# A change to a kernel

A Trainium2 kernel in raw Bass. Each change is traced through the code before it is run; then its result is given, and at the end why.

## The reference

~~~python
import numpy as np
import jax
import jax.numpy as jnp
def _softmax(x, axis=-1):
    return jax.nn.softmax(x, axis=axis)
def _gelu(x):
    return jax.nn.gelu(x, approximate=True)
def _silu(x):
    return jax.nn.silu(x)
def _sigmoid(x):
    return jax.nn.sigmoid(x)
def _layernorm(x, axis=-1, eps=1e-05):
    m = jnp.mean(x, axis=axis, keepdims=True)
    v = jnp.var(x, axis=axis, keepdims=True)
    return (x - m) / jnp.sqrt(v + eps)
def _scatter_add(tgt, idx, src, axis=0):
    return tgt.at[idx].add(src)
def _segment_sum(src, seg, n):
    return jax.ops.segment_sum(src, seg, n)
kernel_name = 'mk_adj_resnorm_d1_adj_r2_5c7c2e'
def setup_inputs(seed: int=0):
    np.random.seed(seed)
    _w = jnp.asarray
    def _rec_inputs():
        import jax
        import jax.numpy as jnp
        _gk = jax.random.key(seed)
        x = 7.22e-05 + 1 * jax.random.normal(jax.random.fold_in(_gk, 1), (1354, 512), jnp.float32)
        _a = jax.random.bernoulli(jax.random.fold_in(_gk, 2), 0.0014771, (1354, 1354))
        _a = jnp.logical_or(_a, jnp.swapaxes(_a, -1, -2))
        _a = jnp.logical_or(_a, jnp.eye(1354, dtype=bool))
        _af = _a.astype(jnp.float32)
        _d = jnp.maximum(_af.sum(-1), 1.0) ** (-0.5)
        _af = _af * _d[..., :, None] * _d[..., None, :]
        adj = _af
        return (x, adj)
    x, adj = _rec_inputs()
    def _L0_gnn_setup():
        import jax, jax.numpy as jnp
        import numpy as np
        N = 4096
        D = 512
        def adjacent_mat(adj):
            adj = adj + jnp.eye(adj.shape[0], dtype=adj.dtype)
            deg = jnp.sum(adj, axis=1)
            dinv = jnp.where(deg > 0, deg ** (-0.5), 0.0).astype(adj.dtype)
            return dinv[:, None] * adj * dinv[None, :]
        key = jax.random.key(seed)
        k1, k2 = jax.random.split(key)
        x = jax.random.normal(k1, (N, D), dtype=jnp.float32)
        Coefficient2 = 1e-08 * jnp.ones((N, N), dtype=jnp.float32)
        A = jax.random.uniform(k2, (N, N), dtype=jnp.float32)
        return {'x': x, 'Coefficient2': Coefficient2, 'A': A}
    _L0_gnn_all = _L0_gnn_setup()
    _L0_gnn_in = {k: v for k, v in _L0_gnn_all.items() if k in ()}
    del _L0_gnn_all
    return {'x': x, 'adj': adj}
def reference(x, adj):
    import jax
    import jax.numpy as jnp
    def _L0_gnn_ref(x, Coefficient2, A):
        import jax, jax.numpy as jnp
        import numpy as np
        N = 4096
        D = 512
        def adjacent_mat(adj):
            adj = adj + jnp.eye(adj.shape[0], dtype=adj.dtype)
            deg = jnp.sum(adj, axis=1)
            dinv = jnp.where(deg > 0, deg ** (-0.5), 0.0).astype(adj.dtype)
            return dinv[:, None] * adj * dinv[None, :]
        A_c = jax.lax.stop_gradient(A)
        adj = adjacent_mat((A_c + A_c.T) * 0.5)
        y = Coefficient2 @ adj
        y = y @ x
        return y
    x = _layernorm(x + _L0_gnn_ref(x, adj, adj), axis=-1)
    return x
_drawn_inputs = setup_inputs
def setup_inputs(seed=0):
    import zlib
    import numpy as np
    out = dict(_drawn_inputs(seed))
    spreads = {}
    factors = {}
    for name, (base, spread) in spreads.items():
        noise = np.random.default_rng([zlib.crc32(name.encode()), seed]).standard_normal(out[name].shape)
        drawn = base * np.exp(spread * noise) if base else spread * noise
        out[name] = jnp.asarray(drawn.astype(out[name].dtype))
    for name, factor in factors.items():
        out[name] = (out[name] * factor).astype(out[name].dtype)
    return out
~~~

## The kernel

This version passes the check below.

~~~python
import concourse.bass as bass
from concourse import mybir
from contextlib import ExitStack
def gcn_residual_layernorm_kernel(nc: bass.Bass, x: bass.AP, adj: bass.AP, adjt: bass.AP, out: bass.AP):
    fp32 = mybir.dt.float32
    f32r = mybir.dt.float32r
    ALU = mybir.AluOpType
    ACT = mybir.ActivationFunctionType
    P = 128
    N, D = x.shape
    NT = (N + P - 1) // P
    FULL = NT - 1
    T = FULL
    TAIL = N - FULL * P
    G1 = 8
    SW = G1 * P
    RW = N - SW
    EPS = 1e-5
    BIG = 1e38
    NRING = 8
    NOWN = 2
    NX = 5
    NSLOT = 3
    HW2 = 768
    TW = 1376
    SPLIT = 64
    KH = FULL // 2
    DUP1 = 48
    DUP2 = TAIL - DUP1
    WARM, WARM2 = 12, 10
    LOADS = [0, 1, 2, 3, 4, 5, 6, 7, T, 8, 9]
    PASS1 = [0, 1, 2, 3, 4, 5, 6, 7, 8, T, 9]
    PASS2 = [T, 0, 1, 2, 3, 4, 5, 6, 7, 8, 9]
    FULLS = list(range(FULL))
    LAST_ACC = [10, 8, 9]
    U_ORDER = [*range(G1), *LAST_ACC]
    AT_BANK = (3, 4, 5, 6)
    LAST_BANK = (7, 0)
    def rows(t):
        return TAIL if t == T else P
    def loaded(k):
        return LOADS.index(k)
    def bank2(m):
        return m - G1
    def u_slot(m):
        return (0, 1, T)[m - G1]
    def chunks(d):
        return ((0, 512), (512, SW), (SW, N)) if d == 0 else ((0, SW), (SW, N))
    def s_count(d):
        return sum(len(chunks(j)) for j in range(d + 1))
    def hi_pieces(k):
        return ((0, 256), (256, SW)) if k < 3 else ((0, SW),)
    def lo_pieces(k):
        return ((0, 256), (256, SW)) if k == 0 else ((0, SW),)
    def count(pieces, k, c0):
        return sum(len(pieces(j)) for j in FULLS[:k]) + [c[0] for c in pieces(k)].index(c0) + 1
    def all_of(pieces, k):
        return count(pieces, k, pieces(k)[-1][0])
    ctx = ExitStack()
    with ctx:
        def sb(name, shape, dt=fp32):
            return ctx.enter_context(nc.sbuf_tensor(name, shape, dt))
        def sem(name):
            return ctx.enter_context(nc.semaphore(name))
        w_hi = sb("w_hi", [P, NSLOT * SW], f32r)
        w_lo = sb("w_lo", [P, NSLOT * SW], f32r)
        v_hi = sb("v_hi", [P, NT, D], f32r)
        v_lo = sb("v_lo", [P, NT, D], f32r)
        v_x = sb("v_x", [P, D], f32r)
        t_hi = sb("t_hi", [P, TW], f32r)
        t_lo = sb("t_lo", [P, TW], f32r)
        with nc.sbuf_tensor("ring_early", [P, NRING - NOWN, N], fp32) as ring_early:
            pass
        u_hi = sb("u_hi", [P, G1, D], f32r)
        u_lo = sb("u_lo", [P, G1, D], f32r)
        xs = sb("xs", [P, NX, D])
        ring_own = sb("ring_own", [P, NOWN, N])
        AT = sb("AT", [P, NT, N])
        S2 = sb("S2", [P, FULL, RW])
        ident2 = sb("ident2", [P, P])
        sums = sb("sums", [P, NT, 3])
        sum01 = sb("sum01", [P, 1])
        deg = sb("deg", [P, NT])
        positive = sb("positive", [P, NT])
        power = sb("power", [P, NT])
        dinv = sb("dinv", [P, NT])
        mhalf = sb("mhalf", [P, 1])
        stats = sb("stats", [P, 2, 6])
        mv = sb("mv", [P, 2, 2])
        veps = sb("veps", [P, 2])
        rstd = sb("rstd", [P, 2])
        bank = [ctx.enter_context(nc.psum_tensor(f"bank{b}", [P, 512], fp32)) for b in range(8)]
        a_here = [sem(f"a_here{d}") for d in range(NT)]
        at_here = [sem(f"at_here{d}") for d in range(NT)]
        ca_here = [sem(f"ca_here{c}") for c in range(3)]
        ct_here = [sem(f"ct_here{c}") for c in range(3)]
        x_here = [sem(f"x_here{e}") for e in range(NX)]
        res_here = [sem(f"res_here{e}") for e in range(NX)]
        fills = sem("fills")
        zeroed = sem("zeroed")
        consts = sem("consts")
        diag_done = sem("diag_done")
        s_done = sem("s_done")
        sum_done = sem("sum_done")
        deg_done = sem("deg_done")
        mask_done = sem("mask_done")
        pow_done = sem("pow_done")
        dinv_done = sem("dinv_done")
        x_hi_done = sem("x_hi_done")
        x_lo_done = sem("x_lo_done")
        w_hi_done = sem("w_hi_done")
        w_lo_done = sem("w_lo_done")
        t_hi_done = sem("t_hi_done")
        t_lo_done = sem("t_lo_done")
        x_packed = sem("x_packed")
        t_packed = sem("t_packed")
        at_packed = sem("at_packed")
        u_packed = sem("u_packed")
        p1_done = sem("p1_done")
        p1_acc = sem("p1_acc")
        p2_done = sem("p2_done")
        p2_acc = sem("p2_acc")
        u_hi_done = sem("u_hi_done")
        u_lo_done = sem("u_lo_done")
        w2_hi_done = sem("w2_hi_done")
        w2_lo_done = sem("w2_lo_done")
        h_hi_done = sem("h_hi_done")
        h_lo_done = sem("h_lo_done")
        h_done = sem("h_done")
        last_done = sem("last_done")
        res_done = sem("res_done")
        stats_done = sem("stats_done")
        mean_done = sem("mean_done")
        veps_done = sem("veps_done")
        rstd_done = sem("rstd_done")
        ln_done = sem("ln_done")
        out_done = [sem(f"out_done{e}") for e in range(NX)]
        out_end = sem("out_end")
        block = ctx.enter_context(nc.Block())
        def words(ap):
            return ap.bitcast(fp32)
        def x_uses(e):
            return len(range(e, NT, NX))
        def x_landed(d):
            return 16 * (d // NX + 1) + (16 if LOADS[d] == T else 0)
        def res_landed(i):
            return 16 * (i // NX + 1) + (16 if i == T else 0)
        def ring_strip(d, p, c0, c1):
            r = d % NRING
            return ring_own[:p, r, c0:c1] if r < NOWN else ring_early[:p, r - NOWN, c0:c1]
        def u_part(hi, m):
            if m < G1:
                return (u_hi if hi else u_lo)[:, m, :]
            return (v_hi if hi else v_lo)[:, u_slot(m), :]
        def slot1(w, k, c0, c1):
            at = (k % NSLOT) * SW
            return w[:, at + c0:at + c1]
        def slot2(w, k):
            at = (NSLOT - 1) * SW + (k % 3) * RW
            return w[:, at:at + RW]
        def slot3(w, i, h, m):
            at = ((2 * i + h) % 4) * HW2
            return w[:, at:at + KH * m]
        @block.sync
        def _(sp):
            def load_x(d):
                k, e = LOADS[d], d % NX
                if d >= NX:
                    sp.wait_ge(x_hi_done, d - NX + 1)
                    sp.wait_ge(x_lo_done, d - NX + 1)
                load_rows(xs[:, e, :], x, k, x_here[e])
            def load_rows(dst, src, k, done):
                if k < FULL:
                    sp.dma_start(dst[0:P, :], src[k * P:(k + 1) * P, :]).then_inc(done, 16)
                else:
                    sp.dma_start(dst[0:SPLIT, :], src[k * P:k * P + SPLIT, :]).then_inc(done, 16)
                    sp.dma_start(dst[SPLIT:TAIL, :], src[k * P + SPLIT:N, :]).then_inc(done, 16)
            for c, (c0, c1) in enumerate(chunks(0)):
                sp.dma_start(ring_strip(0, P, c0, c1), adj[0:P, c0:c1]).then_inc(ca_here[c], 16)
            load_x(0)
            for d in range(1, NT):
                k = LOADS[d]
                if d >= NRING:
                    j = LOADS[d - NRING]
                    if j == T:
                        sp.wait_ge(t_hi_done, 1)
                        sp.wait_ge(t_lo_done, 1)
                    else:
                        sp.wait_ge(w_hi_done, all_of(hi_pieces, j))
                        sp.wait_ge(w_lo_done, all_of(lo_pieces, j))
                load_rows(ring_strip(d, P, 0, N), adj, k, a_here[d])
                load_rows(AT[:, k, :], adjt, k, at_here[d])
                load_x(d)
            def pack_high(hi, done):
                sp.dma_start(words(v_x[0:64, :]), words(hi[0:64, :])).then_inc(done, 16)
                sp.dma_start(words(v_x[64:TAIL, :]), words(hi[64:TAIL, :])).then_inc(done, 16)
            def pack_low(hi, lo, done):
                sp.dma_start(words(hi[TAIL:TAIL + DUP1, :]), words(lo[0:DUP1, :])).then_inc(done, 16)
                sp.dma_start(words(v_x[TAIL:TAIL + DUP2, :]), words(lo[DUP1:TAIL, :])).then_inc(done, 16)
            def pack_t(n, done):
                sp.wait_ge(t_hi_done, n)
                sp.wait_ge(t_lo_done, n)
                sp.dma_start(words(t_hi[TAIL:TAIL + DUP1, :N]), words(t_hi[0:DUP1, :N])).then_inc(done, 16)
                sp.dma_start(words(t_lo[TAIL:TAIL + DUP2, :N]), words(t_hi[DUP1:TAIL, :N])).then_inc(done, 16)
            def load_residual(i):
                load_rows(xs[:, i % NX, :], x, i, res_here[i % NX])
            sp.wait_ge(x_hi_done, loaded(T) + 1)
            sp.wait_ge(x_lo_done, loaded(T) + 1)
            pack_high(v_hi[:, T, :], x_packed)
            pack_low(v_hi[:, T, :], v_lo[:, T, :], x_packed)
            pack_t(1, t_packed)
            sp.wait_ge(x_hi_done, NT)
            sp.wait_ge(x_lo_done, NT)
            for i in range(NX):
                load_residual(i)
            pack_t(2, at_packed)
            sp.wait_ge(u_hi_done, G1 + 1)
            pack_high(v_hi[:, u_slot(T), :], u_packed)
            sp.wait_ge(u_lo_done, G1 + 1)
            pack_low(v_hi[:, u_slot(T), :], v_lo[:, u_slot(T), :], u_packed)
            for i in range(NT):
                p, e = rows(i), i % NX
                sp.wait_ge(ln_done, i + 1)
                p = min(p, SPLIT) if i == T else p
                sp.dma_start(out[i * P:i * P + p, :], xs[:p, e, :]).then_inc(out_done[e], 16)
                if i + NX < NT:
                    sp.wait_ge(out_done[e], 16 * (i // NX + 1))
                    load_residual(i + NX)
            for e in range(NX):
                sp.wait_ge(out_done[e], 16 * x_uses(e))
            sp.wait_ge(out_end, 16)
        @block.gpsimd
        def _(pool):
            nc.gpsimd.memset(ident2[:], 0.0).then_inc(fills, 1)
            nc.gpsimd.memset(mhalf[:], -0.5).then_inc(fills, 1)
            pool.wait_ge(fills, 2)
            nc.gpsimd.affine_select(out=ident2[:], in_=ident2[:], compare_op=ALU.not_equal, fill=2.0, base=0,
                                    pattern=[[-1, P]], channel_multiplier=1).then_inc(consts, 1)
            pool.wait_ge(consts, 1)
            for d in range(NT):
                k = LOADS[d]
                p, c = rows(k), k * P
                if d == 0:
                    pool.wait_ge(ca_here[0], 16)
                else:
                    pool.wait_ge(a_here[d], 16 if k < FULL else 32)
                nc.gpsimd.tensor_tensor(ring_strip(d, p, c, c + p), ring_strip(d, p, c, c + p), ident2[:p, :p],
                                        ALU.add).then_inc(diag_done, 1)
                pool.wait_ge(deg_done, d + 1)
                nc.gpsimd.tensor_tensor(power[:p, k:k + 1], deg[:p, k:k + 1], mhalf[:p, :],
                                        ALU.pow).then_inc(pow_done, 1)
            for i in range(NT):
                p, e = rows(i), i % 2
                pool.wait_ge(veps_done, i + 1)
                nc.gpsimd.tensor_tensor(rstd[:p, e:e + 1], veps[:p, e:e + 1], mhalf[:p, :],
                                        ALU.pow).then_inc(rstd_done, 1)
        def wait_slot1(eng, k):
            if k >= NSLOT:
                eng.wait_ge(p1_done, PASS1.index(k - NSLOT) + 1)
        def wait_slot2(eng, k):
            if k < 3:
                eng.wait_ge(p1_done, PASS1.index(FULL - 2) + 1)
            else:
                eng.wait_ge(p2_done, PASS2.index(k - 3) + 1)
        def wait_slot3(eng, i, h):
            if i == 0:
                eng.wait_ge(p1_acc, G1)
            elif i == 1:
                eng.wait_ge(p2_acc, 3)
            else:
                eng.wait_ge(h_done, 2 * i + h - 3)
        def at_source(i, h, m):
            return AT[:, h * KH:(h + 1) * KH, i * P:i * P + m]
        def at_part(w, i, h, m):
            return slot3(w, i, h, m).rearrange("p (k c) -> p k c", c=m)
        def wait_u(eng, m):
            if m < G1:
                eng.wait_ge(p1_acc, m + 1)
            else:
                eng.wait_ge(p2_acc, LAST_ACC.index(m) + 1)
        def u_bank(m):
            return bank[m] if m < G1 else bank[bank2(m)]
        @block.scalar
        def _(act):
            for c, (c0, c1) in enumerate(chunks(0)):
                act.dma_start(AT[:, 0, c0:c1], adjt[0:P, c0:c1]).then_inc(ct_here[c], 16)
            def x_high(d):
                k, e = LOADS[d], d % NX
                p = rows(k)
                act.wait_ge(x_here[e], x_landed(d))
                nc.scalar.activation(v_hi[:p, k, :], xs[:p, e, :], ACT.Copy, scale=0.5).then_inc(x_hi_done, 1)
            def w_high(d):
                k = LOADS[d]
                act.wait_ge(dinv_done, d + 1)
                if k == T:
                    nc.scalar.activation(t_hi[:TAIL, :N], ring_strip(d, TAIL, 0, N), ACT.Copy,
                                         scale=dinv[:TAIL, k:k + 1]).then_inc(t_hi_done, 1)
                    return
                wait_slot1(act, k)
                for c0, c1 in hi_pieces(k):
                    nc.scalar.activation(slot1(w_hi, k, c0, c1), ring_strip(d, P, c0, c1), ACT.Copy,
                                         scale=dinv[:, k:k + 1]).then_inc(w_hi_done, 1)
            def w2_high(k):
                wait_slot2(act, k)
                nc.scalar.activation(slot2(w_hi, k), S2[:, k, :], ACT.Copy,
                                     scale=dinv[:, k:k + 1]).then_inc(w2_hi_done, 1)
            def u_high(m):
                p = rows(m)
                wait_u(act, m)
                nc.scalar.activation(u_part(True, m)[:p, :], u_bank(m)[:p, :], ACT.Copy,
                                     scale=dinv[:p, m:m + 1]).then_inc(u_hi_done, 1)
            def at_high(i, h):
                m = rows(i)
                wait_slot3(act, i, h)
                nc.scalar.activation(at_part(w_hi, i, h, m), at_source(i, h, m), ACT.Copy).then_inc(h_hi_done, 1)
            for d in range(NT):
                x_high(d)
                w_high(d)
            act.wait_ge(dinv_done, NT)
            for k in range(3):
                w2_high(k)
            for m in range(G1):
                u_high(m)
            w2_high(3)
            w2_high(4)
            act.wait_ge(p2_done, 1)
            nc.scalar.activation(t_hi[:TAIL, :N], AT[:TAIL, T, :], ACT.Copy).then_inc(t_hi_done, 1)
            w2_high(5)
            at_high(0, 0)
            w2_high(6)
            at_high(0, 1)
            for k in range(7, FULL):
                w2_high(k)
            for m in LAST_ACC:
                u_high(m)
            for i in range(1, NT):
                for h in range(2):
                    at_high(i, h)
            act.wait_ge(ln_done, NT)
            act.dma_start(out[T * P + SPLIT:N, :], xs[SPLIT:TAIL, T % NX, :]).then_inc(out_end, 16)
        @block.vector
        def _(dve):
            for tile in (t_hi, t_lo, v_hi[:, T, :], v_x):
                nc.vector.memset(words(tile[96:P, :]), 0.0).then_inc(zeroed, 1)
            def form_s(d):
                k = LOADS[d]
                p = rows(k)
                dve.wait_ge(diag_done, d + 1)
                for c, (c0, c1) in enumerate(chunks(d)):
                    if d == 0:
                        dve.wait_ge(ca_here[c], 16)
                        dve.wait_ge(ct_here[c], 16)
                    else:
                        dve.wait_ge(a_here[d], 16 if k < FULL else 32)
                        dve.wait_ge(at_here[d], 16 if k < FULL else 32)
                    dst = S2[:, k, :] if c0 == SW and k < FULL else ring_strip(d, p, c0, c1)
                    nc.vector.scalar_tensor_tensor(dst, ring_strip(d, p, c0, c1), 1.0, AT[:p, k, c0:c1],
                                                   ALU.mult, ALU.add,
                                                   accum_out=sums[:p, k, c:c + 1]).then_inc(s_done, 1)
                    if d == 0 and c == 1:
                        dve.wait_ge(s_done, 2)
                        nc.vector.tensor_scalar(sum01[:, :], sums[:, 0, 0:1], sums[:, 0, 1:2], None,
                                                ALU.add).then_inc(sum_done, 1)
            def degree(d):
                k = LOADS[d]
                p = rows(k)
                dve.wait_ge(s_done, s_count(d))
                if d == 0:
                    dve.wait_ge(sum_done, 1)
                    first, second = sum01[:, :], sums[:, 0, 2:3]
                else:
                    first, second = sums[:p, k, 0:1], sums[:p, k, 1:2]
                nc.vector.tensor_scalar(deg[:p, k:k + 1], first, second, 0.5, ALU.add,
                                        ALU.mult).then_inc(deg_done, 1)
                dve.wait_ge(deg_done, d + 1)
                nc.vector.tensor_scalar(positive[:p, k:k + 1], deg[:p, k:k + 1], 0.0, None,
                                        ALU.is_gt).then_inc(mask_done, 1)
            def x_low(d):
                k, e = LOADS[d], d % NX
                p = rows(k)
                dve.wait_ge(x_hi_done, d + 1)
                nc.vector.scalar_tensor_tensor(v_lo[:p, k, :], xs[:p, e, :], 0.5, words(v_hi[:p, k, :]),
                                               ALU.mult, ALU.subtract).then_inc(x_lo_done, 1)
            def inverse(d):
                k = LOADS[d]
                p = rows(k)
                dve.wait_ge(pow_done, d + 1)
                dve.wait_ge(mask_done, d + 1)
                nc.vector.tensor_scalar(dinv[:p, k:k + 1], power[:p, k:k + 1], BIG, positive[:p, k:k + 1],
                                        ALU.min, ALU.mult).then_inc(dinv_done, 1)
            def w_low(d):
                k = LOADS[d]
                if k == T:
                    dve.wait_ge(t_hi_done, 1)
                    nc.vector.scalar_tensor_tensor(t_lo[:TAIL, :N], ring_strip(d, TAIL, 0, N), dinv[:TAIL, k:k + 1],
                                                   words(t_hi[:TAIL, :N]), ALU.mult,
                                                   ALU.subtract).then_inc(t_lo_done, 1)
                    return
                wait_slot1(dve, k)
                for c0, c1 in lo_pieces(k):
                    dve.wait_ge(w_hi_done, count(hi_pieces, k, c0) if k == 0 else all_of(hi_pieces, k))
                    nc.vector.scalar_tensor_tensor(slot1(w_lo, k, c0, c1), ring_strip(d, P, c0, c1),
                                                   dinv[:, k:k + 1], words(slot1(w_hi, k, c0, c1)), ALU.mult,
                                                   ALU.subtract).then_inc(w_lo_done, 1)
            def w2_low(k):
                wait_slot2(dve, k)
                dve.wait_ge(w2_hi_done, k + 1)
                nc.vector.scalar_tensor_tensor(slot2(w_lo, k), S2[:, k, :], dinv[:, k:k + 1],
                                               words(slot2(w_hi, k)), ALU.mult,
                                               ALU.subtract).then_inc(w2_lo_done, 1)
            def u_low(m):
                p = rows(m)
                dve.wait_ge(u_hi_done, U_ORDER.index(m) + 1)
                nc.vector.scalar_tensor_tensor(u_part(False, m)[:p, :], u_bank(m)[:p, :], dinv[:p, m:m + 1],
                                               words(u_part(True, m)[:p, :]), ALU.mult,
                                               ALU.subtract).then_inc(u_lo_done, 1)
            def at_low(i, h):
                m = rows(i)
                wait_slot3(dve, i, h)
                dve.wait_ge(h_hi_done, 2 * i + h + 1)
                nc.vector.tensor_tensor(at_part(w_lo, i, h, m), at_source(i, h, m), words(at_part(w_hi, i, h, m)),
                                        ALU.subtract).then_inc(h_lo_done, 1)
            def add_residual(i, b, n, c0=0, c1=D):
                p, e = rows(i), i % NX
                nc.vector.tensor_tensor(xs[:p, e, c0:c1], b[:p, c0:c1], xs[:p, e, c0:c1],
                                        ALU.add).then_inc(res_done, 1)
                dve.wait_ge(res_done, n + 1)
                nc.vector.bn_stats(stats[:p, n % 2, :], xs[:p, e, c0:c1]).then_inc(stats_done, 1)
            def residual(i):
                dve.wait_ge(res_here[i % NX], res_landed(i))
                dve.wait_ge(h_done, 2 * i + 2)
                add_residual(i, bank[AT_BANK[i % 4]], i)
            def normalise(i, st, n):
                p, e, g = rows(i), i % NX, i % 2
                dve.wait_ge(stats_done, n)
                nc.vector.bn_aggr(mv[:p, g, :], st).then_inc(mean_done, 1)
                dve.wait_ge(mean_done, i + 1)
                nc.vector.tensor_scalar(veps[:p, g:g + 1], mv[:p, g, 1:2], EPS, None, ALU.add).then_inc(veps_done, 1)
                dve.wait_ge(rstd_done, i + 1)
                nc.vector.tensor_scalar(xs[:p, e, :], xs[:p, e, :], mv[:p, g, 0:1], rstd[:p, g:g + 1],
                                        ALU.subtract, ALU.mult).then_inc(ln_done, 1)
            for d in range(NT):
                form_s(d)
                degree(d)
                if d >= 2:
                    w_low(d - 1)
                inverse(d)
                x_low(d)
                if d == 0:
                    w_low(0)
            w_low(NT - 1)
            dve.wait_ge(dinv_done, NT)
            for k in range(3):
                w2_low(k)
            for m in range(G1):
                u_low(m)
            w2_low(3)
            w2_low(4)
            dve.wait_ge(p2_done, 1)
            dve.wait_ge(t_hi_done, 2)
            nc.vector.tensor_tensor(t_lo[:TAIL, :N], AT[:TAIL, T, :], words(t_hi[:TAIL, :N]),
                                    ALU.subtract).then_inc(t_lo_done, 1)
            w2_low(5)
            at_low(0, 0)
            w2_low(6)
            at_low(0, 1)
            for k in range(7, FULL):
                w2_low(k)
            for m in LAST_ACC:
                u_low(m)
            at_low(1, 0)
            at_low(1, 1)
            for i in range(FULL):
                if i + 2 < NT:
                    at_low(i + 2, 0)
                residual(i)
                if i + 2 < NT:
                    at_low(i + 2, 1)
                normalise(i, stats[:, i % 2, :], i + 1)
            dve.wait_ge(res_here[FULL % NX], res_landed(FULL))
            for g in range(2):
                dve.wait_ge(last_done, g + 1)
                add_residual(FULL, bank[LAST_BANK[g]], FULL + g, g * D // 2, (g + 1) * D // 2)
            normalise(FULL, stats[:TAIL, :, :], NT + 1)
        @block.tensor
        def _(pe):
            def warm_up(n):
                for _ in range(n):
                    nc.tensor.matmul(bank[0][:, 0:P], ident2[:, :], ident2[:, :], start=True, stop=True)
            def product(dst, hi, lo, v_high, v_low, first, last):
                nc.tensor.matmul(dst, hi, v_high, start=first, stop=False)
                nc.tensor.matmul(dst, hi, v_low, start=False, stop=False)
                return nc.tensor.matmul(dst, lo, v_high, start=False, stop=last)
            def packed_product(dst, col, m, s, first, last, c0=0, c1=D):
                nc.tensor.matmul(dst, t_hi[:, col:col + m], v_hi[:, s, c0:c1], start=first, stop=False)
                return nc.tensor.matmul(dst, t_lo[:, col:col + m], v_x[:, c0:c1], start=False, stop=last)
            pe.wait_ge(consts, 1)
            warm_up(WARM)
            pe.wait_ge(ct_here[0], 16)
            warm_up(WARM2)
            for n, k in enumerate(PASS1):
                first, last = n == 0, n == NT - 1
                if k == T:
                    pe.wait_ge(zeroed, 4)
                    pe.wait_ge(x_packed, 64)
                    pe.wait_ge(t_packed, 32)
                    for m in range(G1):
                        ins = packed_product(bank[m][:, :], m * P, P, T, first, last)
                    ins.then_inc(p1_done, 1)
                    continue
                if last:
                    pe.wait_ge(x_lo_done, loaded(k) + 1)
                    pe.wait_ge(w_hi_done, all_of(hi_pieces, k))
                    pe.wait_ge(w_lo_done, all_of(lo_pieces, k))
                    for m in range(G1):
                        product(bank[m][:, :], slot1(w_hi, k, m * P, m * P + P), slot1(w_lo, k, m * P, m * P + P),
                                v_hi[:, k, :], v_lo[:, k, :], first, last).then_inc(p1_acc, 1)
                    continue
                pe.wait_ge(x_hi_done, loaded(k) + 1)
                for c0, c1 in hi_pieces(k):
                    pe.wait_ge(w_hi_done, count(hi_pieces, k, c0))
                    for m in range(c0 // P, c1 // P):
                        nc.tensor.matmul(bank[m][:, :], slot1(w_hi, k, m * P, m * P + P), v_hi[:, k, :],
                                         start=first, stop=False)
                    if c0 == 0:
                        pe.wait_ge(x_lo_done, loaded(k) + 1)
                    for m in range(c0 // P, c1 // P):
                        nc.tensor.matmul(bank[m][:, :], slot1(w_hi, k, m * P, m * P + P), v_lo[:, k, :],
                                         start=False, stop=False)
                for c0, c1 in lo_pieces(k):
                    pe.wait_ge(w_lo_done, count(lo_pieces, k, c0))
                    for m in range(c0 // P, c1 // P):
                        ins = nc.tensor.matmul(bank[m][:, :], slot1(w_lo, k, m * P, m * P + P), v_hi[:, k, :],
                                               start=False, stop=False)
                ins.then_inc(p1_done, 1)
            for n, k in enumerate(PASS2):
                first, last = n == 0, n == NT - 1
                if k < FULL:
                    pe.wait_ge(w2_hi_done, k + 1)
                    pe.wait_ge(w2_lo_done, k + 1)
                for m in LAST_ACC:
                    p, col = rows(m), (m - G1) * P
                    dst = bank[bank2(m)][:p, :]
                    if k == T:
                        pe.wait_ge(u_lo_done, bank2(m) + 1)
                        ins = packed_product(dst, SW + col, p, T, first, last)
                    else:
                        ins = product(dst, slot2(w_hi, k)[:, col:col + p], slot2(w_lo, k)[:, col:col + p],
                                      v_hi[:, k, :], v_lo[:, k, :], first, last)
                    if last:
                        ins.then_inc(p2_acc, 1)
                if not last:
                    ins.then_inc(p2_done, 1)
            def half(i, h, dst, first, c0=0, c1=D):
                m = rows(i)
                for k in range(h * KH, (h + 1) * KH):
                    if i == 0:
                        pe.wait_ge(u_lo_done, U_ORDER.index(k) + 1)
                    col = (k - h * KH) * m
                    ins = product(dst, slot3(w_hi, i, h, m)[:, col:col + m], slot3(w_lo, i, h, m)[:, col:col + m],
                                  u_part(True, k)[:, c0:c1], u_part(False, k)[:, c0:c1],
                                  first and k == 0, False)
                return ins
            for i in range(FULL):
                dst = bank[AT_BANK[i % 4]][:, :]
                if i < 4:
                    pe.wait_ge(u_lo_done, AT_BANK[i] + 1)
                else:
                    pe.wait_ge(res_done, i - 3)
                for h in range(2):
                    pe.wait_ge(h_hi_done, 2 * i + h + 1)
                    pe.wait_ge(h_lo_done, 2 * i + h + 1)
                    ins = half(i, h, dst, h == 0)
                    if h == 0:
                        ins.then_inc(h_done, 1)
                if i == 0:
                    pe.wait_ge(u_packed, 64)
                    pe.wait_ge(at_packed, 32)
                packed_product(dst, i * P, P, u_slot(T), False, True).then_inc(h_done, 1)
            pe.wait_ge(h_hi_done, 2 * NT)
            pe.wait_ge(h_lo_done, 2 * NT)
            for g in range(2):
                c0, c1 = g * D // 2, (g + 1) * D // 2
                dst = bank[LAST_BANK[g]][:TAIL, c0:c1]
                for h in range(2):
                    half(FULL, h, dst, h == 0, c0, c1)
                packed_product(dst, FULL * P, TAIL, u_slot(T), False, True, c0, c1).then_inc(last_done, 1)
_INS = ["x", "adj"]
def kernel(**inputs):
    import numpy as _np
    import concourse.bacc as _bacc
    from concourse import mybir as _mybir
    from concourse.bass_utils import run_bass_kernel_spmd as _run
    nc = _bacc.Bacc("TRN2", target_bir_lowering=False, num_devices=1)
    arrays, args = {}, []
    laid = {"x": inputs["x"], "adj": inputs["adj"], "adjt": _np.asarray(inputs["adj"]).T}
    for name in ("x", "adj", "adjt"):
        a = _np.ascontiguousarray(laid[name])
        arrays[f"in_{name}"] = a
        args.append(nc.dram_tensor(f"in_{name}", a.shape, _mybir.dt.from_np(a.dtype), kind="ExternalInput").ap())
    shape = inputs["x"].shape
    args.append(nc.dram_tensor("out", shape, _mybir.dt.from_np(_np.dtype("float32")), kind="ExternalOutput").ap())
    gcn_residual_layernorm_kernel(nc, *args)
    r = _run(nc, [arrays], core_ids=[0])
    return r.results[0]["out"]
~~~

## The check

Each version is built for the chip and then run in the instruction-level simulator with its race detector on. The run must end, and the outputs must be finite and agree with the reference within bounds. A version can fail by a data race, a semaphore race, a deadlock, NaN or inf, wrong values, a read of memory that it has not written, or a refusal by the build. The simulator fills memory that was never written with NaN and refuses most reads of bytes that still belong to an earlier tile.

## Change 1, to the kernel above

~~~diff
--- before.py
+++ after.py
@@ -28,8 +28,8 @@
     DUP1 = 48
     DUP2 = TAIL - DUP1
     WARM, WARM2 = 12, 10
-    LOADS = [0, 1, 2, 3, 4, 5, 6, 7, T, 8, 9]
-    PASS1 = [0, 1, 2, 3, 4, 5, 6, 7, 8, T, 9]
+    LOADS = [T, 0, 1, 2, 3, 4, 5, 6, 7, 8, 9]
+    PASS1 = [T, 0, 1, 2, 3, 4, 5, 6, 7, 8, 9]
     PASS2 = [T, 0, 1, 2, 3, 4, 5, 6, 7, 8, 9]
     FULLS = list(range(FULL))
     LAST_ACC = [10, 8, 9]
@@ -45,9 +45,10 @@
     def u_slot(m):
         return (0, 1, T)[m - G1]
     def chunks(d):
-        return ((0, 512), (512, SW), (SW, N)) if d == 0 else ((0, SW), (SW, N))
+        return ((0, 704), (704, N)) if d == 0 else ((0, SW), (SW, N))
     def s_count(d):
-        return sum(len(chunks(j)) for j in range(d + 1))
+        return 2 * (d + 1)
+    T_PIECES = ((0, 256), (256, N))
     def hi_pieces(k):
         return ((0, 256), (256, SW)) if k < 3 else ((0, SW),)
     def lo_pieces(k):
@@ -78,8 +79,7 @@
         AT = sb("AT", [P, NT, N])
         S2 = sb("S2", [P, FULL, RW])
         ident2 = sb("ident2", [P, P])
-        sums = sb("sums", [P, NT, 3])
-        sum01 = sb("sum01", [P, 1])
+        sums = sb("sums", [P, NT, 2])
         deg = sb("deg", [P, NT])
         positive = sb("positive", [P, NT])
         power = sb("power", [P, NT])
@@ -92,8 +92,8 @@
         bank = [ctx.enter_context(nc.psum_tensor(f"bank{b}", [P, 512], fp32)) for b in range(8)]
         a_here = [sem(f"a_here{d}") for d in range(NT)]
         at_here = [sem(f"at_here{d}") for d in range(NT)]
-        ca_here = [sem(f"ca_here{c}") for c in range(3)]
-        ct_here = [sem(f"ct_here{c}") for c in range(3)]
+        ca_here = [sem(f"ca_here{c}") for c in range(2)]
+        ct_here = [sem(f"ct_here{c}") for c in range(2)]
         x_here = [sem(f"x_here{e}") for e in range(NX)]
         res_here = [sem(f"res_here{e}") for e in range(NX)]
         fills = sem("fills")
@@ -101,7 +101,6 @@
         consts = sem("consts")
         diag_done = sem("diag_done")
         s_done = sem("s_done")
-        sum_done = sem("sum_done")
         deg_done = sem("deg_done")
         mask_done = sem("mask_done")
         pow_done = sem("pow_done")
@@ -142,7 +141,7 @@
         def x_uses(e):
             return len(range(e, NT, NX))
         def x_landed(d):
-            return 16 * (d // NX + 1) + (16 if LOADS[d] == T else 0)
+            return 16 * (d // NX + 1) + (16 if d % NX == loaded(T) % NX else 0)
         def res_landed(i):
             return 16 * (i // NX + 1) + (16 if i == T else 0)
         def ring_strip(d, p, c0, c1):
@@ -176,14 +175,15 @@
                     sp.dma_start(dst[0:SPLIT, :], src[k * P:k * P + SPLIT, :]).then_inc(done, 16)
                     sp.dma_start(dst[SPLIT:TAIL, :], src[k * P + SPLIT:N, :]).then_inc(done, 16)
             for c, (c0, c1) in enumerate(chunks(0)):
-                sp.dma_start(ring_strip(0, P, c0, c1), adj[0:P, c0:c1]).then_inc(ca_here[c], 16)
+                sp.dma_start(ring_strip(0, SPLIT, c0, c1), adj[T * P:T * P + SPLIT, c0:c1]).then_inc(ca_here[c], 16)
+                sp.dma_start(ring_own[SPLIT:TAIL, 0, c0:c1], adj[T * P + SPLIT:N, c0:c1]).then_inc(ca_here[c], 16)
             load_x(0)
             for d in range(1, NT):
                 k = LOADS[d]
                 if d >= NRING:
                     j = LOADS[d - NRING]
                     if j == T:
-                        sp.wait_ge(t_hi_done, 1)
+                        sp.wait_ge(t_hi_done, 2)
                         sp.wait_ge(t_lo_done, 1)
                     else:
                         sp.wait_ge(w_hi_done, all_of(hi_pieces, j))
@@ -198,7 +198,7 @@
                 sp.dma_start(words(hi[TAIL:TAIL + DUP1, :]), words(lo[0:DUP1, :])).then_inc(done, 16)
                 sp.dma_start(words(v_x[TAIL:TAIL + DUP2, :]), words(lo[DUP1:TAIL, :])).then_inc(done, 16)
             def pack_t(n, done):
-                sp.wait_ge(t_hi_done, n)
+                sp.wait_ge(t_hi_done, n + 1)
                 sp.wait_ge(t_lo_done, n)
                 sp.dma_start(words(t_hi[TAIL:TAIL + DUP1, :N]), words(t_hi[0:DUP1, :N])).then_inc(done, 16)
                 sp.dma_start(words(t_lo[TAIL:TAIL + DUP2, :N]), words(t_hi[DUP1:TAIL, :N])).then_inc(done, 16)
@@ -241,9 +241,9 @@
                 k = LOADS[d]
                 p, c = rows(k), k * P
                 if d == 0:
-                    pool.wait_ge(ca_here[0], 16)
+                    pool.wait_ge(ca_here[1], 32)
                 else:
-                    pool.wait_ge(a_here[d], 16 if k < FULL else 32)
+                    pool.wait_ge(a_here[d], 16)
                 nc.gpsimd.tensor_tensor(ring_strip(d, p, c, c + p), ring_strip(d, p, c, c + p), ident2[:p, :p],
                                         ALU.add).then_inc(diag_done, 1)
                 pool.wait_ge(deg_done, d + 1)
@@ -283,7 +283,8 @@
         @block.scalar
         def _(act):
             for c, (c0, c1) in enumerate(chunks(0)):
-                act.dma_start(AT[:, 0, c0:c1], adjt[0:P, c0:c1]).then_inc(ct_here[c], 16)
+                act.dma_start(AT[:SPLIT, T, c0:c1], adjt[T * P:T * P + SPLIT, c0:c1]).then_inc(ct_here[c], 16)
+                act.dma_start(AT[SPLIT:TAIL, T, c0:c1], adjt[T * P + SPLIT:N, c0:c1]).then_inc(ct_here[c], 16)
             def x_high(d):
                 k, e = LOADS[d], d % NX
                 p = rows(k)
@@ -293,8 +294,9 @@
                 k = LOADS[d]
                 act.wait_ge(dinv_done, d + 1)
                 if k == T:
-                    nc.scalar.activation(t_hi[:TAIL, :N], ring_strip(d, TAIL, 0, N), ACT.Copy,
-                                         scale=dinv[:TAIL, k:k + 1]).then_inc(t_hi_done, 1)
+                    for c0, c1 in T_PIECES:
+                        nc.scalar.activation(t_hi[:TAIL, c0:c1], ring_strip(d, TAIL, c0, c1), ACT.Copy,
+                                             scale=dinv[:TAIL, k:k + 1]).then_inc(t_hi_done, 1)
                     return
                 wait_slot1(act, k)
                 for c0, c1 in hi_pieces(k):
@@ -345,32 +347,24 @@
             def form_s(d):
                 k = LOADS[d]
                 p = rows(k)
-                dve.wait_ge(diag_done, d + 1)
                 for c, (c0, c1) in enumerate(chunks(d)):
+                    if d > 0 or c == 1:
+                        dve.wait_ge(diag_done, d + 1)
                     if d == 0:
-                        dve.wait_ge(ca_here[c], 16)
-                        dve.wait_ge(ct_here[c], 16)
+                        dve.wait_ge(ca_here[c], 32)
+                        dve.wait_ge(ct_here[c], 32)
                     else:
-                        dve.wait_ge(a_here[d], 16 if k < FULL else 32)
-                        dve.wait_ge(at_here[d], 16 if k < FULL else 32)
+                        dve.wait_ge(a_here[d], 16)
+                        dve.wait_ge(at_here[d], 16)
                     dst = S2[:, k, :] if c0 == SW and k < FULL else ring_strip(d, p, c0, c1)
                     nc.vector.scalar_tensor_tensor(dst, ring_strip(d, p, c0, c1), 1.0, AT[:p, k, c0:c1],
                                                    ALU.mult, ALU.add,
                                                    accum_out=sums[:p, k, c:c + 1]).then_inc(s_done, 1)
-                    if d == 0 and c == 1:
-                        dve.wait_ge(s_done, 2)
-                        nc.vector.tensor_scalar(sum01[:, :], sums[:, 0, 0:1], sums[:, 0, 1:2], None,
-                                                ALU.add).then_inc(sum_done, 1)
             def degree(d):
                 k = LOADS[d]
                 p = rows(k)
                 dve.wait_ge(s_done, s_count(d))
-                if d == 0:
-                    dve.wait_ge(sum_done, 1)
-                    first, second = sum01[:, :], sums[:, 0, 2:3]
-                else:
-                    first, second = sums[:p, k, 0:1], sums[:p, k, 1:2]
-                nc.vector.tensor_scalar(deg[:p, k:k + 1], first, second, 0.5, ALU.add,
+                nc.vector.tensor_scalar(deg[:p, k:k + 1], sums[:p, k, 0:1], sums[:p, k, 1:2], 0.5, ALU.add,
                                         ALU.mult).then_inc(deg_done, 1)
                 dve.wait_ge(deg_done, d + 1)
                 nc.vector.tensor_scalar(positive[:p, k:k + 1], deg[:p, k:k + 1], 0.0, None,
@@ -391,7 +385,7 @@
             def w_low(d):
                 k = LOADS[d]
                 if k == T:
-                    dve.wait_ge(t_hi_done, 1)
+                    dve.wait_ge(t_hi_done, 2)
                     nc.vector.scalar_tensor_tensor(t_lo[:TAIL, :N], ring_strip(d, TAIL, 0, N), dinv[:TAIL, k:k + 1],
                                                    words(t_hi[:TAIL, :N]), ALU.mult,
                                                    ALU.subtract).then_inc(t_lo_done, 1)
@@ -457,7 +451,7 @@
             w2_low(3)
             w2_low(4)
             dve.wait_ge(p2_done, 1)
-            dve.wait_ge(t_hi_done, 2)
+            dve.wait_ge(t_hi_done, 3)
             nc.vector.tensor_tensor(t_lo[:TAIL, :N], AT[:TAIL, T, :], words(t_hi[:TAIL, :N]),
                                     ALU.subtract).then_inc(t_lo_done, 1)
             w2_low(5)
@@ -501,11 +495,21 @@
             for n, k in enumerate(PASS1):
                 first, last = n == 0, n == NT - 1
                 if k == T:
-                    pe.wait_ge(zeroed, 4)
-                    pe.wait_ge(x_packed, 64)
-                    pe.wait_ge(t_packed, 32)
+                    pe.wait_ge(x_hi_done, 1)
                     for m in range(G1):
-                        ins = packed_product(bank[m][:, :], m * P, P, T, first, last)
+                        for j, (c0, c1) in enumerate(T_PIECES):
+                            if c0 == m * P:
+                                pe.wait_ge(t_hi_done, j + 1)
+                        nc.tensor.matmul(bank[m][:, :], t_hi[:TAIL, m * P:m * P + P], v_hi[:TAIL, T, :],
+                                         start=True, stop=False)
+                    pe.wait_ge(x_lo_done, 1)
+                    for m in range(G1):
+                        nc.tensor.matmul(bank[m][:, :], t_hi[:TAIL, m * P:m * P + P], v_lo[:TAIL, T, :],
+                                         start=False, stop=False)
+                    pe.wait_ge(t_lo_done, 1)
+                    for m in range(G1):
+                        ins = nc.tensor.matmul(bank[m][:, :], t_lo[:TAIL, m * P:m * P + P], v_hi[:TAIL, T, :],
+                                               start=False, stop=False)
                     ins.then_inc(p1_done, 1)
                     continue
                 if last:
@@ -533,6 +537,9 @@
                         ins = nc.tensor.matmul(bank[m][:, :], slot1(w_lo, k, m * P, m * P + P), v_hi[:, k, :],
                                                start=False, stop=False)
                 ins.then_inc(p1_done, 1)
+            pe.wait_ge(zeroed, 4)
+            pe.wait_ge(x_packed, 64)
+            pe.wait_ge(t_packed, 32)
             for n, k in enumerate(PASS2):
                 first, last = n == 0, n == NT - 1
                 if k < FULL:
~~~

### Trace

1. Hunks in order.
- LOADS and PASS1 now start with T (T = 10, TAIL = 1354 − 1280 = 74).
- chunks(0) becomes (0,704),(704,1354); s_count is 2(d+1); T_PIECES is added.
- sums shrinks to [P,NT,2]; sum01 goes; ca_here and ct_here have 2 entries; sum_done goes.
- x_landed alters the extra 16.
- sync: first strip is the tail of adj in two DMAs per chunk; the d−NRING wait for T uses t_hi_done 2; pack_t waits n+1.
- gpsimd: d==0 waits ca_here[1] ≥ 32; other d waits a_here 16.
- scalar: adjt tail into AT[:, T]; w_high(T) in two pieces.
- vector: form_s waits, degree, w_low(T), second t_lo wait 3.
- tensor: T in pass 1 unpacked; packing waits moved before PASS2.

2. d to k: d=0→T, d=1→0, …, d=10→9. For d≥1, k<FULL, so load_rows gives one DMA and 16 on a_here[d] and at_here[d]. The waits of 16 match. AT[:, k, :] for k=T is written by act DMAs only, rows 0:64 and 64:74. a_here[0] and at_here[0] are unused.

3. First strip. ring_strip(0, SPLIT, …) is ring_own[:64, 0, c0:c1]; the second DMA writes ring_own[64:74, 0]. ca_here[c] reaches 32 by two DMAs, and the wait is for the full 32. Same for ct_here. Sixteen of one could mix with the other at an intermediate value, but 32 is the total, so the value is unambiguous. PE waits ct_here[0] ≥ 16, with two DMAs of 16 on that semaphore in flight: could different increments meet that wait? Both DMAs come from act's queue; increments in parts can sum to 16 from either. The diff leaves this line: `pe.wait_ge(ct_here[0], 16)`. Before, ct_here[0] had exactly one DMA. Now its final value is 32 and the wait at 16 can be met by either DMA or a mixture. The Trainium skill's DMA page warns that with two DMAs in flight on one semaphore a wait for a lower count can pass with neither landed. PE reads no AT after it; it only paces warm_up(WARM2), whose operand is ident2 guarded by consts. So no data hazard follows, but the semaphore wait is ambiguous in exactly the sense the check names as a semaphore race.

4. Are other multi-DMA semaphores waited at partial values in the passing code? x_here[e]: T at d=8, e=3, previously 16 for d=3 then 48 for d=8; d=8's load followed x_hi_done of d=3, so ordered. out_done: waited before the next use of the slot. x_packed 64, t_packed 32, at_packed 32, u_packed 64: all totals. res_here: i=10, e=0: loads i=0, 5, 10; waits 16, 32, 64; each next load follows out_done, which follows ln_done, which follows the wait. So the passing code never waits at a partial value with two DMAs in flight. The new wait is the first.

5. x_landed. loaded(T)=0, so e=0 gets extra 16 for d=0, 5, 10: 32, 48, 64. x_here[0]: d=0 adds 32, d=5 adds 16 (48), d=10 adds 16 (64). Others: d=1→16, d=6→32. Closed. d=5's load waits x_hi_done ≥ 1, after act waited 32.

6. gpsimd at d=0: diagonal columns 1280:1354 in chunk 1 (704:1354), `pool.wait_ge(ca_here[1], 32)`. DVE form_s chunk 0 covers 0:704 without diag_done; no overlap with 1280:1354. Chunk 1 waits diag_done ≥ 1. k<FULL at d≥1 waits diag before c=0. Closed. dst for T is the ring itself, in place as before.

7. sums: chunks always two, indices 0 and 1. s_count(0)=2, matching two s_done increments. degree reads columns 0 and 1 after s_done. No reader of sum01 or sum_done remains.

8. Vector order: d=0: form_s, degree, inverse, x_low(0), w_low(0) with k=T, waiting t_hi_done 2. Act: x_high(0), w_high(0) with dinv_done 1, two pieces. Act's x_high(1) follows. d=1: no w_low; d=2: w_low(1). w_low(10) at the end. No cycle: act needs only dinv_done(d+1) and wait_slot1; DVE needs pow_done from pool.
wait_slot1(k=3): p1_done ≥ PASS1.index(0)+1 = 2. p1_done: T gives 1, k=0 gives 2. At d=4, DVE runs form_s(4) then w_low(3) (k=2), which needs no slot; at d=5 w_low(4), k=3, needs p1_done 2, i.e. x_lo, w_lo of k=0, done earlier. Slot2 k<3: PASS1.index(8)+1 = 10; the pass emits T and 0..8, ten increments. Closes.

9. w_hi_done all_of counts by k in FULLS order; activations follow order 0..9. Ring reuse: d=8 (k=7) waits j=T with t_hi 2, t_lo 1; d=9, j=0; d=10, j=1. The slot r=0's other readers, the DVE form_s and gpsimd's diagonal add, precede these.

10. Aliasing. ring_early precedes and shares space with u_hi, u_lo, xs? The `with` frees it, and u_hi, u_lo overlay it: ring_early is 6·1354·4 = 32,496 bytes per partition, u pair 2·8·512·4 = 32,768. u writes follow p1_acc, when all slots 2..7 have been consumed: d=2..7, 10. p1_acc's product waits `w_hi_done`/`w_lo_done` for k=9, and both count the earlier strips. Closed. xs then starts past 32,496. T's strip is now in ring_own, outside it.

11. PE pass 1 on T: t_hi[:TAIL], v_hi[:TAIL,T] with K=74. Pieces: m=0 waits 1, m=2 (256) waits 2. Bank 0 was used by warm_up on the same engine; start=True clears. x_lo_done 1 and t_lo_done 1 guard v_lo and t_lo. For k=0, first is False and its hi matmul passes start=False. product for last k=9 ends stop True. Accumulation is well formed.
DVE memset rows 96:128 of t_hi and others; K=74 does not touch them. zeroed is waited before PASS2.

12. Packing writes. pack_low writes v_hi rows 74:122 of T, and v_x rows; pack_t writes t_hi rows 74:122, t_lo rows 74:100. DVE memset rows 96:128 overlap DMA rows; ordered via t_lo_done and x_lo_done, later on DVE. Does pass 1 PE read rows 0:74 while the DMA writes 74:122? Disjoint partitions. Later t_hi rewrites wait p2_done ≥ 1, after t_packed. u_high(10) writes v_hi T after p2_acc. pack_t(2): waits t_hi 3, t_lo 2: three t_hi increments in total. Closed. v_hi slots 0, 1 are overwritten after p2_acc.

13. SP's pack_high waits x_hi_done ≥ loaded(T)+1 = 1; it runs after all loads. No deadlock.

14. Weighing: data order, counts, aliasing and numerics close. The one open item is `pe.wait_ge(ct_here[0], 16)` against two concurrent +16 DMAs. Both are issued back to back on act with nothing between, so neither order nor which completion satisfies the wait is fixed. A race detector over semaphores meets it right at the start, on every schedule. The forecast is a semaphore race, with a pass possible if the detector tolerates a wait guarding no data.

Verdict before the run: it fails with a semaphore race (chance of passing: 24 in 100).

### Result

The version failed with a semaphore race.

~~~text
SemaphoreRace: PE (I-887) waits for semaphore $124 ct_here0 >= 16, which can be met by Activation (I-251) (incremented it to 16) and also by Activation (I-252) (incremented it to 32): on hardware the wait may pass after either.
~~~

## Trying a fix

Steps 3 and 14 found this fault. PE (I-887) waits for `ct_here0` >= 16 between its warm-ups, while Activation's I-251 and I-252 raise it to 16 and 32. The wait needs the total, 32; every other changed DMA wait already counts its total.

~~~diff
--- before.py
+++ after.py
@@ -491,5 +491,5 @@
             pe.wait_ge(consts, 1)
             warm_up(WARM)
-            pe.wait_ge(ct_here[0], 16)
+            pe.wait_ge(ct_here[0], 32)
             warm_up(WARM2)
             for n, k in enumerate(PASS1):
~~~

Both tail DMAs of chunk 0 add 16 to `ct_here[0]` and nothing else raises it, so 32 is its final value and no lone increment can meet the wait. Neither DMA waits for PE, so no deadlock arises. The risk is a fault hidden behind this early stop, in the ring reuse, the pass 1 counts or the partial-row packing; recounted, `p1_done` still reaches 10 before slot 2 reuse and `t_hi_done` reaches 3. A pass is likely. Chance of passing: 90 in 100.

The patched version passed the check.

The run confirms that the raised wait removes the message and that no second fault hid behind it; the patched version was not run on a chip. The patch cures the ambiguous wait. It gives up letting `warm_up(WARM2)` start before both parts of chunk 0 have landed. "Every other changed DMA wait already counts its total" is false: `x_here[0]` is waited at 32 and 48 before 64, safely, since `load_x` orders the later loads.

## Why change 1 failed

An increment that a wait for at least a count does not need, but that could help to meet it in place of one it counted, is safe only when it is ordered after that wait or after the increments the wait counted. That rule for counted waits decides the case, and the message applies it: nothing orders the completions of the two tail DMAs against each other, and nothing orders either after PE's wait. Before the change one DMA raised the semaphore, so 16 was its whole count.

By the code, a chip would not compute anything wrong here: `form_s` has its own full wait, and `consts` guards `ident2`.

The trace in hindsight. Step 3 decided it, and step 4's claim holds on recount: the other shared DMA semaphores are waited at totals or with a wait between loads.

Step 8 is false in "act needs only dinv_done(d+1) and wait_slot1": `x_high` also waits `x_here[e]` for `x_landed(d)`, and from d=5 those loads wait `x_hi_done` and `x_lo_done` of d−5. That adds earlier trips only, so no cycle follows.

The patched version, which differs from the failing one only in the wait value, settles for the simulator the doubts on slot reuse, packing rows and accumulation. Step 14's allowance that the detector might tolerate a wait guarding no data is settled: it does not.

To carry over. When a change splits one DMA into two that raise the same semaphore, look up every wait on that semaphore on every engine, pacing waits included, and check that each asks for the new total, or that every increment it does not count is ordered after the wait or after the increments it counts, as with `x_here[0]`.
